# A change to a kernel

A Trainium2 kernel in Tile for eight cores. Each change is traced through the code before it is run; then its result is given, and at the end why.

## The inputs

From the reference program:

~~~python
kernel_name = 'mk_flamingo_gated_d2_seqx_r4_c39691'
~~~

The reference program's inputs, by name, type and shape, before any split over the cores:

~~~text
x: bfloat16 [2, 512, 1024]
ctx_4096: bfloat16 [2, 1024, 1024]
g_xattn: bfloat16 [2]
g_ffn: bfloat16 [2]
L0_xattn_x1_scale: bfloat16 [1]
L0_xattn_x1_zp: bfloat16 [1]
L0_xattn_x2_scale: bfloat16 [1]
L0_xattn_x2_zp: bfloat16 [1]
L0_ffn_W_org: bfloat16 [1024, 1024]
L0_ffn_lora_down: bfloat16 [8, 1024, 64]
L0_ffn_lora_up: bfloat16 [8, 64, 1024]
L0_ffn_lora_keys: bfloat16 [8, 128]
L0_ffn_Wq: bfloat16 [128, 1024]
L1_xattn_Wq: bfloat16 [1024, 1024]
L1_xattn_Wk: bfloat16 [1024, 256]
L1_xattn_Wv: bfloat16 [1024, 256]
L1_xattn_Wo: bfloat16 [1024, 1024]
L1_ffn_gate_w: bfloat16 [1025, 3]
L1_ffn_gate_b: bfloat16 [3]
L1_ffn_w1: bfloat16 [3, 1024, 1024]
L1_ffn_b1: bfloat16 [3, 1024]
L1_ffn_w2: bfloat16 [3, 1024, 1024]
L1_ffn_b2: bfloat16 [3, 1024]
~~~

## The kernel

This version passes the check below. Parts that the changes do not touch are left out, as marked.

~~~python
import contextlib
import math
import numpy as np
import concourse.bass as bass
import concourse.tile as tile
from concourse import mybir
from concourse.libnrt import PhysicalAddress
from concourse.kernels.custom_comms import subchip_allgather
from concourse.kernels.custom_comms.operand import DstId, remote_transfer
F32 = mybir.dt.float32
BF = mybir.dt.bfloat16
U8 = mybir.dt.uint8
# ... lines 13 to 15 left out
AX = mybir.AxisListType
PSUM = bass.MemoryType.PSUM
GROUPS = [list(range(8))]
N_ARMS = subchip_allgather.NODE * (1 if subchip_allgather.plan(4, 0) == subchip_allgather.plan(4, 1) else 4)
D = 1024
KT = 8
HD = 32
VL = int(512 * 0.3)
SHIFT = 66.0
SUM_LO = 1e-30
SUM_HI = 1e32
CH = 256
IN_FLIGHT = 4
def input_shard_spec():
    return {
        "x": ("core_a", ("core_b", "hbm"), None),
        "ctx_4096": ("core_a", None, None),
        "L0_ffn_W_org": (("core_a", "core_b", "hbm"), None),
    }
def kernel(tc, ins, outs):
    nc = tc.nc
    out = outs[0]
    S, V, A, P, T = nc.sync, nc.vector, nc.scalar, nc.gpsimd, nc.tensor
    ident_np = np.eye(128, dtype=np.float32)
    tab = np.zeros((8, 128, 18), np.float32)
    for r in range(8):
        row = (r % 4) * 128 + np.arange(128)
        for R in range(8):
            tab[r, :, R] = float(R // 4 == r // 4)
            tab[r, :, 8 + R] = float(R == 4 * (r // 4))
        tab[r, :, 16] = (row < VL) / (VL * 1024.0)
        tab[r, :, 17] = (row >= VL) / ((512 - VL) * 1024.0)
    ident_d = nc.inline_tensor(ident_np, name="ident_np")
    tab_d = nc.inline_tensor(tab.reshape(8 * 128, 18), name="tab_np")
    ENG = mybir.EngineType
    with contextlib.ExitStack() as es:
        cp = es.enter_context(tc.tile_pool(name="cp", bufs=1))
# ... lines 53 to 61 stand in the diff
        def wide(i):
            return slots[i][:].rearrange("p (k n) -> p k n", k=KT)
        def ld(dst, src, gate=True):
            d = S.dma_start(out=dst, in_=src)
            if gate:
                if len(flight) >= IN_FLIGHT:
                    tc.add_manual_dep(
                        d.ins, flight[-IN_FLIGHT].ins.name,
                        mybir.DependencyInfo(mybir.DependencyClass.Sync, mybir.DependencyReason.DATA),
                        reason="bounded loads in flight")
                flight.append(d)
            return d
        def load_w(slot, ap, interleaved):
            t = wide(slot)
            if interleaved:
                v = ap.rearrange("(n p k) c -> p n k c", n=2, k=4)
                for n in range(2):
                    for k in range(0, 4, 2):
                        ld(t[:, 4 * n + k:4 * n + k + 2, :], v[:, n, k:k + 2])
            else:
                v = ap.rearrange("(k p) c -> p k c", p=128)
                for k in range(0, KT, 2):
                    ld(t[:, k:k + 2, :], v[:, k:k + 2])
            return t
        early = slots[0]
        craw = wide(1)
        q2 = wide(2)
        early2 = slots[3]
        wkv = early[:, 0:4096].rearrange("p (a k n) -> p a k n", a=2, k=KT)
        cT = early[:, 4096:6144].rearrange("p (k n) -> p k n", k=KT)
        lwq = early[:, 6144:7168]
        wTf = early[:, 7168:8192]
        wT = wTf.rearrange("p (k n) -> p k n", k=KT)
        q2u = early2[:, 0:4096].bitcast(U8).rearrange("p (k n) -> p k n", k=KT)
        wo_raw = early2[:, 4096:5120]
        kvo = early2[:, 5120:6144]
        q1b = early2[:, 6144:7168]
        q1u = early2[:, 7168:7680].bitcast(U8)
        sc_bf = cp.tile([128, 8], BF, name="sc_bf")
        x_bf = cp.tile([128, D], BF, name="x_bf")
        def ld_scale(eng, i, nm):
            eng.dma_start(out=sc_bf[:, 4 + i:5 + i], in_=ins[nm][None, :].to_broadcast([128, 1]))
        ld(x_bf[:], ins["x"][0])
        ld_scale(A, 2, "L0_xattn_x2_scale")
        ld_scale(A, 3, "L0_xattn_x2_zp")
        ld_scale(A, 0, "L0_xattn_x1_scale")
        ld_scale(S, 1, "L0_xattn_x1_zp")
        ident = cp.tile([128, 128], BF, name="ident")
        P.dma_start(out=ident[:], in_=ident_d[:, :])
        cv = ins["ctx_4096"][0].rearrange("(k p) n -> p k n", p=128)
        for k in range(KT):
            ld(craw[:, k, :], cv[:, k])
            if k == 5:
                for i, nm in enumerate(("g_xattn", "g_ffn")):
                    ld(sc_bf[:, 2 * i:2 * i + 2], ins[nm][None, :].to_broadcast([128, 2]), gate=False)
        ld(wo_raw[:], ins["L0_ffn_W_org"][:, :])
        for a, nm in enumerate(("L1_xattn_Wk", "L1_xattn_Wv")):
            for k in range(0, KT, 4):
                ld(wkv[:, a, k:k + 4], ins[nm].rearrange("(k p) n -> p k n", p=128)[:, k:k + 4])
        lkeys = cp.tile([8, 128], BF, name="lkeys")
        ld(lkeys[:], ins["L0_ffn_lora_keys"][:, :], gate=False)
        ld(lwq[:], ins["L0_ffn_Wq"][:, :])
        wTall = slots[4][:].rearrange("p (r f) -> p r f", r=8)
        lora = slots[5][:].rearrange("p (a k n) -> p a k n", a=2, k=KT)
        ldv = ins["L0_ffn_lora_down"].rearrange("e (n p k) r -> p n e (k r)", n=2, k=4)
        ldn = lora[:, 0].rearrange("p k n -> p (k n)").rearrange("p (n e k r) -> p n e k r", n=2, e=8, k=4)
        for n in range(2):
            for e in range(0, 8, 4):
                ld(ldn[:, n, e:e + 4].rearrange("p e k r -> p e (k r)"), ldv[:, n, e:e + 4])
        lupv = ins["L0_ffn_lora_up"].rearrange("e r n -> (e r) n").rearrange("(j p) n -> p j n", p=128)
        lup = lora[:, 1].rearrange("p k n -> p (k n)").rearrange("p (j n) -> p j n", j=4)
        for j in range(4):
            ld(lup[:, j], lupv[:, j])
        wq = load_w(6, ins["L1_xattn_Wq"], True)
        gw_bf = cp.tile([128, KT, 3], BF, name="gw_bf")
        ld(gw_bf[:].rearrange("p (n k) c -> p n (k c)", n=2),
           ins["L1_ffn_gate_w"][0:D, :].rearrange("(n p k) c -> p n (k c)", n=2, k=4), gate=False)
        gwl = cp.tile([128, 6], BF, name="gwl")
        ld(gwl[:, 0:3], ins["L1_ffn_gate_w"][D:D + 1, :].to_broadcast([128, 3]), gate=False)
        ld(gwl[:, 3:6], ins["L1_ffn_gate_b"][None, :].to_broadcast([128, 3]), gate=False)
        b1r = cp.tile([24, 128], BF, name="b1r")
        ld(b1r[:], ins["L1_ffn_b1"].rearrange("e (k p) -> (e k) p", p=128), gate=False)
        b2 = cp.tile([3, D], BF, name="b2")
        ld(b2[:], ins["L1_ffn_b2"][:, :], gate=False)
        wqp = wide(7)
        K2 = [cp.tile([128, D], BF, name=f"K2_{u}") for u in range(4)]
        V2 = cp.tile([128, KT, 8, HD + 1], BF, name="V2")
        m4z = [cp.tile([128, 4, 128], BF, name=f"m4z{u}") for u in range(4)]
        Q2 = [cp.tile([128, 4, 128], BF, name=f"Q2_{u}") for u in range(4)]
        Qm = [cp.tile([128, 4, 128], BF, name=f"Qm_{u}") for u in range(4)]
        ones_bf = cp.tile([128, 128], BF, name="ones_bf")
# ... lines 153 to 159 stand in the diff
        V.memset(pay[:], 0.0)
        V.memset(ones_f[:], 1.0)
        for u in range(1, 4):
            V.memset(m4z[u][:], 0.0)
# ... lines 164 to 178 stand in the diff
            ve = sp.tile([128, 1], F32, name="ve")
            V.tensor_scalar(ve[:], mv[:, 1:2], 1e-5, None, ALU.add)
            rstd = sp.tile([128, 1], F32, name="rstd")
            P.tensor_tensor(rstd[:], ve[:], nhalf[:], ALU.pow)
            return mv, rstd
        def neg_mean(mv, rstd):
            nmr = sp.tile([128, 1], F32, name="nmr")
            V.tensor_scalar(nmr[:], mv[:, 0:1], rstd[:], -1.0, ALU.mult, ALU.mult)
# ... lines 187 to 226 stand in the diff
        V.reciprocal(rs[:, 1:2], sc[:, 6:7])
        def quant(k, eng):
            if eng is A:
                A.activation(q2u[:, k, :], craw[:, k, :], AF.Identity, scale=rs[:, 1:2], bias=sc[:, 7:8])
            else:
                P.tensor_scalar(q2u[:, k, :], craw[:, k, :], rs[:, 1:2], sc[:, 7:8], ALU.mult, ALU.add)
        def center(k):
            V.tensor_scalar(q2[:, k, :], q2u[:, k, :], sc[:, 7:8], None, ALU.subtract)
        mv, rstd = stats_end(st)
        quant(0, A)
        quant(1, P)
        V.tensor_copy(sc[:, 4:6], sc_bf[:, 4:6])
        V.reciprocal(rs[:, 0:1], sc[:, 4:5])
        nmr = neg_mean(mv, rstd)
        qa = sp.tile([128, 2], F32, name="qa")
        V.tensor_scalar(qa[:, 0:1], rstd[:], rs[:, 0:1], None, ALU.mult)
        V.tensor_scalar(qa[:, 1:2], nmr[:], rs[:, 0:1], sc[:, 5:6], ALU.mult, ALU.add)
# ... lines 244 to 273 stand in the diff
            g1(k)
        pt = p1.tile([128, KT, 128], BF, name="pt", tag="b1")
        for n in range(2):
            for k in range(4):
                T.transpose(pt[:, 4 * n + k, :], wo_raw[:, n * 512 + k:(n + 1) * 512:4], ident[:])
        A.copy(wT[:], pt[:])
# ... lines 280 to 358 stand in the diff
                    remote_transfer(
                        dst_ids=[DstId(rid=PhysicalAddress.from_phys(w.dst).rid, pnc=PhysicalAddress.from_phys(w.dst).pnc)],
                        dma_engine_mask=w.engines, remote_sem=cc.sems[0].sem, src=kvo, dst=kvs[:, me.rank, :])
# ... lines 362 to 386 stand in the diff
        V.reduce_sum(ls[:], lg[:], axis=AX.X)
        nmx = sp.tile([128, 1], F32, name="nmx")
        V.tensor_reduce(nmx[:], ls[:], AX.X, ALU.max, negate=True)
        ce = sp.tile([128, 8], F32, name="ce")
        cs = sp.tile([128, 1], F32, name="cs")
        A.activation(ce[:], ls[:], AF.Exp, bias=nmx[:], accum_out=cs[:])
        cr = sp.tile([128, 1], F32, name="cr")
        V.reciprocal(cr[:], cs[:])
        cf = sp.tile([128, 4], F32, name="cf")
        for hh in range(2):
            q = slice(64 * hh, 64 * hh + 64)
            V.tensor_scalar(cf[q, :], ce[q, hh:8:2], cr[q, :], None, ALU.mult)
# ... lines 399 to 410 stand in the diff
        w2 = [load_w(4 + e, ins["L1_ffn_w2"][e], False) for e in range(2)]
        def put_k(u, cpy):
            g, a = u // 2, u % 2
            for i in range(2):
                cpy(K2[u][64 * i:64 * i + HD, :].rearrange("p (r c) -> p r c", r=4),
                    kvs[64 * i + 32 * a:64 * i + 32 * a + HD, :, g * 256:(g + 1) * 256])
# ... lines 417 to 444 stand in the diff
        def row_max(u, j, full):
            if full:
                for i in range(2):
                    ps = p2.tile([128, D], F32, name="psM", tag="b2")
                    for n in range(2):
                        T.matmul(ps[:, n * 512:(n + 1) * 512], lhsT=Q2[u][64 * i:64 * i + 64, j, :],
# ... lines 451 to 480 stand in the diff
                for i in range(2):
                    T.matmul(ps[:, i, :], lhsT=K2[u][64 * i:64 * i + 64, kt * 128:(kt + 1) * 128],
                             rhs=Qm[u][64 * i:64 * i + 64].rearrange("p j q -> p (j q)"), start=True, stop=True)
                pts[u, kt] = ap_.tile([128, 2, 512], BF, name="PT")
# ... lines 485 to 491 stand in the diff
                                 rhs=V2[:, kt, 4 * (u // 2) + u % 2 + 2 * i, :], start=kt + i + j == 0,
                                 stop=kt + i + j == KT + 3)
            def divide(u):
                V.tensor_copy(sums[:, u, :], po[u][:, :, HD])
                rc = sp.tile([128, 8], F32, name="rc")
                V.reciprocal(rc[:], sums[:, u, :])
                V.tensor_scalar(rc[:], rc[:], tg[:, 1:2], None, ALU.mult)
                Ous[u] = ap_.tile([128, 8, HD], BF, name="Ou")
                V.tensor_tensor(Ous[u][:], po[u][:, :, 0:HD], rc[:, :, None].to_broadcast([128, 8, HD]), ALU.mult)
            def put_o(u):
                pto = p1.tile([128, 2, 128], BF, name="pto", tag="b1")
                for i in range(2):
                    T.transpose(pto[:, i, :], Ous[u][:, 4 * i:4 * i + 4, :].rearrange("p j d -> p (j d)"), ident[:])
                k0 = 4 * (u // 2) + u % 2
                V.tensor_copy(OT[:, k0:k0 + 3:2, :], pto[:])
            seq = [(u, kt) for u in range(4) for kt in range(KT)]
            for ix, (u, kt) in enumerate(seq):
                scores(u, kt)
                if kt == 1 and u > 0:
                    put_o(u - 1)
                if ix > 0:
# ... lines 513 to 525 stand in the diff
                if u == 3 and kt == 6:
                    wo_part(korder[3:6])
            pv(3, KT - 1)
            divide(3)
            put_o(3)
            wo_part(korder[6:8])
            return ps_o
        ps_o = attention(False, -SHIFT, None)
        okr = sp.tile([128, 2], F32, name="okr")
        V.tensor_reduce(okr[:, 0:1], sums[:].rearrange("p u x -> p (u x)"), AX.X, ALU.min)
        V.tensor_reduce(okr[:, 1:2], sums[:].rearrange("p u x -> p (u x)"), AX.X, ALU.max)
        okf = sp.tile([128, 2], BF, name="okf")
        V.tensor_scalar(okf[:, 0:1], okr[:, 0:1], SUM_LO, None, ALU.is_ge)
        V.tensor_scalar(okf[:, 1:2], okr[:, 1:2], SUM_HI, None, ALU.is_le)
        pok = p1.tile([1, 2], F32, name="pok", tag="b1")
        T.matmul(pok[:], lhsT=ones_bf[:, 0:1], rhs=okf[:], start=True, stop=True)
        okt = sp.tile([1, 1], F32, name="okt")
# ... lines 543 to 555 stand in the diff
        gwlf = cp.tile([128, 6], F32, name="gwlf")
        V.tensor_copy(gwlf[:], gwl[:])
        glg = sp.tile([128, 3], F32, name="glg")
        V.tensor_tensor(glg[:], pgl[:, 0:3], gwlf[:, 3:6], ALU.add)
        V.tensor_copy(pay[0:1, 1, 2:5], glg[0:1, :])
        b1f = cp.tile([128, 24], F32, name="b1f")
        pb = p1.tile([128, 24], BF, name="pb", tag="b1")
        T.transpose(pb[:], b1r[:], ident[0:24, 0:24])
        V.tensor_copy(b1f[:], pb[:])
        gall = cp.tile([8, 8, 8], F32, name="gall")
# ... lines 566 to 580 stand in the diff
            inc = cc.remote_dma_broadcast_einops(gall[:], pay[:, 1, :], remote_sem=cc.sems[0], repeat="R p f -> S p R f")
# ... lines 582 to 588 stand in the diff
        V.tensor_tensor(gb[:, 0:2], gv[:, 0:2], same_b[:, None, :].to_broadcast([128, 2, 8]), ALU.mult)
        V.tensor_tensor(gb[:, 2:5], gv[:, 2:5], first_b[:, None, :].to_broadcast([128, 3, 8]), ALU.mult)
        vts = sp.tile([128, 5], F32, name="vts")
        V.reduce_sum(vts[:], gb[:], axis=AX.X)
        rat = sp.tile([128, 1], F32, name="rat")
        V.tensor_scalar(rat[:], vts[:, 0:1], 1e-8, None, ALU.add)
        V.reciprocal(rat[:], rat[:])
        V.tensor_tensor(rat[:], rat[:], vts[:, 1:2], ALU.mult)
        LG = sp.tile([128, 2, 3], F32, name="LG")
        V.scalar_tensor_tensor(LG[:, 0, :], gwlf[:, 0:3], rat[:], glg[:], ALU.mult, ALU.add)
        V.scalar_tensor_tensor(LG[:, 1, :], gwlf[:, 0:3], rat[:], vts[:, 2:5], ALU.mult, ALU.add)
        nmx2 = sp.tile([128, 1], F32, name="nmx2")
        V.tensor_reduce(nmx2[:], LG[:, 0, :], AX.X, ALU.max, negate=True)
        gs = sp.tile([128, 3], F32, name="gs")
        gsum = sp.tile([128, 1], F32, name="gsum")
        A.activation(gs[:], LG[:, 0, :], AF.Exp, bias=nmx2[:], accum_out=gsum[:])
        gr = sp.tile([128, 1], F32, name="gr")
        V.reciprocal(gr[:], gsum[:])
        V.tensor_scalar(gs[:], gs[:], gr[:], None, ALU.mult)
        v1 = sp.tile([128, 1], F32, name="v1")
        V.tensor_reduce(v1[:], gs[:], AX.X, ALU.max)
        t1 = sp.tile([128, 4], F32, name="t1")
        V.tensor_tensor(t1[:, 0:1], gs[:, 0:1], gs[:, 1:2], ALU.min)
        V.tensor_tensor(t1[:, 1:2], gs[:, 0:1], gs[:, 1:2], ALU.max)
        V.tensor_tensor(t1[:, 2:3], t1[:, 1:2], gs[:, 2:3], ALU.min)
        V.tensor_tensor(t1[:, 3:4], t1[:, 0:1], t1[:, 2:3], ALU.max)
        den = sp.tile([128, 1], F32, name="den")
        V.scalar_tensor_tensor(den[:], v1[:], 1e-8, t1[:, 3:4], ALU.add, ALU.add)
        V.reciprocal(den[:], den[:])
        V.tensor_tensor(den[:], den[:], tg[:, 3:4], ALU.mult)
        wv = sp.tile([128, 2], F32, name="wv")
        V.tensor_tensor(wv[:, 0:1], v1[:], den[:], ALU.mult)
        V.tensor_tensor(wv[:, 1:2], t1[:, 3:4], den[:], ALU.mult)
        gt = sp.tile([128, 3], F32, name="gt")
        V.tensor_tensor(gt[:, 0:1], LG[:, 1, 0:1], LG[:, 1, 1:2], ALU.is_ge)
        V.tensor_tensor(gt[:, 1:2], LG[:, 1, 0:1], LG[:, 1, 2:3], ALU.is_ge)
        V.tensor_tensor(gt[:, 2:3], LG[:, 1, 1:2], LG[:, 1, 2:3], ALU.is_ge)
        rk = sp.tile([128, 3], F32, name="rk")
        V.scalar_tensor_tensor(rk[:, 0:1], gt[:, 0:1], -1.0, gt[:, 1:2], ALU.mult, ALU.subtract)
        V.tensor_scalar(rk[:, 0:1], rk[:, 0:1], 2.0, None, ALU.add)
        V.scalar_tensor_tensor(rk[:, 1:2], gt[:, 0:1], 1.0, gt[:, 2:3], ALU.add, ALU.subtract)
        V.tensor_tensor(rk[:, 2:3], gt[:, 1:2], gt[:, 2:3], ALU.add)
        cgt = sp.tile([128, 2, 3], F32, name="cgt")
        V.tensor_scalar(cgt[:, 0, :], rk[:], 0.0, wv[:, 0:1], ALU.is_equal, ALU.mult)
        V.tensor_scalar(cgt[:, 1, :], rk[:], 1.0, wv[:, 1:2], ALU.is_equal, ALU.mult)
        cg = sp.tile([128, 3], F32, name="cg")
        V.tensor_tensor(cg[:], cgt[:, 0, :], cgt[:, 1, :], ALU.add)
        dg = cp.tile([128, 3, 128], F32, name="dg")
# ... lines 637 to 643 stand in the diff
        cTb = cp.tile([3, 128], BF, name="cTb")
        V.tensor_copy(cTb[:], pcT[:])
        def scale_act(e):
            for fh in range(2):
                q = slice(4 * fh, 4 * fh + 4)
                V.tensor_tensor(acts[e][:, q], acts[e][:, q], crep[:, e, None, :].to_broadcast([128, 4, 128]), ALU.mult)
        scale_act(0)
        scale_act(1)
        up(2, 0)
        up(2, 1)
        scale_act(2)
        oall = wide(7)
        ofin = cp.tile([128, D], BF, name="ofin")
# ... lines 657 to 669 stand in the diff
            S.dma_start(out=ov[:, :, s], in_=oall[:, :, s])
~~~

## The check

Each version is built for the chip and then run in the instruction-level simulator with its race detector on. The run must end, and the outputs must be finite and agree with the reference within bounds. A version can fail by a data race, a semaphore race, a deadlock, NaN or inf, wrong values, a read of memory that it has not written, or a refusal by the build. The simulator fills memory that was never written with NaN and refuses most reads of bytes that still belong to an earlier tile. Tile gives a tile its slot at its first write; tiles of one tag take their slots in the order in which the code first writes them, while other ready work may be reordered; a deadlock over slots is found when the kernel is built.

## Change 1, to the kernel above

~~~diff
--- before.py
+++ after.py
@@ -53,9 +53,11 @@
         xp = es.enter_context(tc.tile_pool(name="xp", bufs=2))
         sp = es.enter_context(tc.tile_pool(name="sp", bufs=2))
         ap_ = es.enter_context(tc.tile_pool(name="attn", bufs=3))
-        p2 = es.enter_context(tc.tile_pool(name="p2", bufs=2, space=PSUM))
-        pm = es.enter_context(tc.tile_pool(name="pm", bufs=1, space=PSUM))
         p1 = es.enter_context(tc.tile_pool(name="p1", bufs=2, space=PSUM))
+        phase = contextlib.ExitStack()
+        gp = phase.enter_context(tc.tile_pool(name="pa", bufs=6, space=PSUM))
+        def bank(name, shape=(128, 512), dtype=F32):
+            return gp.tile(list(shape), dtype, name=name, tag="g")
         es.enter_context(tc.manual_schedule(engines={ENG.PE, ENG.DVE, ENG.Activation, ENG.Pool, ENG.SP}))
         flight = []
         slots = [cp.tile([128, KT * D], BF, name=f"slot{i}") for i in range(8)]
@@ -153,7 +155,7 @@
         ones_f = cp.tile([128, 128], F32, name="ones_f")
         nhalf = cp.tile([128, 1], F32, name="nhalf")
         pay = cp.tile([8, 2, 8], F32, name="pay")
-        junk = cp.tile([128, D], BF, name="junk")
+        junk = x_bf
         V.memset(m4z[0][:], 0.0)
         V.memset(ones_bf[:], 1.0)
         V.memset(nhalf[:], -0.5)
@@ -164,15 +166,19 @@
         for u in range(2):
             for i in range(2):
                 V.memset(Q2[u][64 * i + 32:64 * i + 64], 0.0)
-        A.activation(junk[:, 0:1], ones_f[:, 0:1], AF.Exp)
-        warm = pm.tile([128, 512], F32, name="warm", tag="m2")
-        for _ in range(14):
-            T.matmul(warm[:], lhsT=ones_bf[:], rhs=m4z[0][:].rearrange("p j q -> p (j q)"), start=True, stop=True)
+        A.activation(pay[:, 1, 5:6], ones_f[0:8, 0:1], AF.Exp)
+        warm = bank("warm")
+        def keep_warm(n):
+            for _ in range(n):
+                T.matmul(warm[:], lhsT=ones_bf[:], rhs=m4z[0][:].rearrange("p j q -> p (j q)"), start=True, stop=True)
+        keep_warm(15)
         identf = cp.tile([128, 128], F32, name="identf")
         tabs = cp.tile([128, 18], F32, name="tabs")
         same_b, first_b, vtm = tabs[:, 0:8], tabs[:, 8:16], tabs[:, 16:18]
+        def halves(t):
+            return [t[:, 0:512], t[:, 512:D]]
         def bn(src, st, i):
-            V.bn_stats(st[:, i, :], src[:, i * 512:(i + 1) * 512])
+            V.bn_stats(st[:, i, :], src[i])
         def stats_end(st):
             mv = sp.tile([128, 2], F32, name="mv")
             V.bn_aggr(mv[:], st[:])
@@ -187,40 +193,40 @@
             return nmr
         def normalise(src, mv, rstd, nmr):
             h = xp.tile([128, D], BF, name="h")
-            V.tensor_scalar(h[:, 0:512], src[:, 0:512], mv[:, 0:1], rstd[:], ALU.subtract, ALU.mult)
-            A.activation(h[:, 512:D], src[:, 512:D], AF.Identity, scale=rstd[:], bias=nmr[:])
+            V.tensor_scalar(h[:, 0:512], src[0], mv[:, 0:1], rstd[:], ALU.subtract, ALU.mult)
+            A.activation(h[:, 512:D], src[1], AF.Identity, scale=rstd[:], bias=nmr[:])
             return h
-        def layer_norm(ps, mid=None):
-            xt = xp.tile([128, D], F32, name="xres")
-            st = sp.tile([128, 2, 6], F32, name="st")
-            A.copy(xt[:, 0:512], ps[:, 0:512])
-            bn(ps, st, 0)
+        def layer_norm(ps, st=None):
+            if st is None:
+                st = sp.tile([128, 2, 6], F32, name="st")
+                bn(ps, st, 0)
             bn(ps, st, 1)
             mv, rstd = stats_end(st)
             nmr = neg_mean(mv, rstd)
-            h = normalise(ps, mv, rstd, nmr)
-            A.copy(xt[:, 512:D], ps[:, 512:D])
-            return xt, h, rstd, nmr
+            return normalise(ps, mv, rstd, nmr), rstd, nmr
+        def keep(ps):
+            xt = xp.tile([128, D], F32, name="xres")
+            for n in range(2):
+                A.copy(xt[:, n * 512:(n + 1) * 512], ps[n])
+            return xt
         def transpose_h(h, scale=None):
             hT = xp.tile([128, KT, 128], BF, name="hT")
-            pt = p1.tile([128, KT, 128], BF, name="pt", tag="b1")
             for n in range(2):
+                pt = bank("pt", (128, 4, 128), BF)
                 for k in range(4):
-                    T.transpose(pt[:, 4 * n + k, :], h[:, n * 512 + k:(n + 1) * 512:4], ident[:])
-            if scale is None:
-                V.tensor_copy(hT[:, 0:4, :], pt[:, 0:4, :])
-                A.copy(hT[:, 4:8, :], pt[:, 4:8, :])
-            else:
-                V.tensor_scalar(hT[:, 0:4, :], pt[:, 0:4, :], scale, None, ALU.mult)
-                A.activation(hT[:, 4:8, :], pt[:, 4:8, :], AF.Copy, scale=scale)
+                    T.transpose(pt[:, k, :], h[:, n * 512 + k:(n + 1) * 512:4], ident[:])
+                dst = hT[:, 4 * n:4 * n + 4, :]
+                if n == 0:
+                    V.tensor_copy(dst, pt[:]) if scale is None else V.tensor_scalar(dst, pt[:], scale, None, ALU.mult)
+                else:
+                    A.copy(dst, pt[:]) if scale is None else A.activation(dst, pt[:], AF.Copy, scale=scale)
             return hT
         def residual(ps, xt):
             for n in range(2):
-                s = slice(n * 512, (n + 1) * 512)
-                T.matmul(ps[:, s], lhsT=identf[:], rhs=xt[:, s], start=True, stop=False)
+                T.matmul(ps[n], lhsT=identf[:], rhs=xt[:, n * 512:(n + 1) * 512], start=True, stop=False)
         st = sp.tile([128, 2, 6], F32, name="st")
-        bn(x_bf, st, 0)
-        bn(x_bf, st, 1)
+        bn(halves(x_bf), st, 0)
+        bn(halves(x_bf), st, 1)
         sc = cp.tile([128, 8], F32, name="sc")
         rs = cp.tile([128, 2], F32, name="rs")
         V.tensor_copy(sc[:, 6:8], sc_bf[:, 6:8])
@@ -244,30 +250,37 @@
         V.tensor_scalar(q1u[:], x_bf[:], qa[:, 0:1], qa[:, 1:2], ALU.mult, ALU.add)
         V.tensor_scalar(q1b[:], q1u[:], sc[:, 5:6], None, ALU.subtract)
         q1T = xp.tile([128, KT, 128], BF, name="hT")
-        pt = p1.tile([128, KT, 128], BF, name="pt", tag="b1")
-        for k in range(KT):
-            T.transpose(pt[:, k, :], q1b[:, k * 128:(k + 1) * 128], ident[:])
+        keep_warm(4)
+        pts = []
+        for n in range(2):
+            pts.append(bank("pt", (128, 4, 128), BF))
+            for k in range(4):
+                T.transpose(pts[n][:, k, :], q1b[:, n * 512 + k * 128:n * 512 + (k + 1) * 128], ident[:])
+        keep_warm(2)
         quant(2, A)
         quant(3, P)
         center(0)
-        V.tensor_copy(q1T[:, 0:4, :], pt[:, 0:4, :])
-        A.copy(q1T[:, 4:8, :], pt[:, 4:8, :])
+        V.tensor_copy(q1T[:, 0:4, :], pts[0][:])
+        A.copy(q1T[:, 4:8, :], pts[1][:])
         center(1)
         quant(4, A)
         quant(5, P)
         center(2)
         center(3)
+        V.tensor_copy(sc[:, 0:4], sc_bf[:, 0:4])
+        tg = cp.tile([128, 4], F32, name="tg")
         quant(6, A)
+        A.activation(tg[:], sc[:, 0:4], AF.Tanh)
         quant(7, P)
         P.dma_start(out=identf[:], in_=ident_d[:, :])
         pidg = nc.gpsimd.partition_id()
         P.dma_start(out=tabs[:], in_=tab_d[bass.ds(pidg * 128, 128), :])
         pidt = nc.tensor.partition_id()
         kk = (pidt % 4) * 2
-        ps_a = p2.tile([128, D], F32, name="ps_a", tag="b2")
+        ps_a = [bank("ps_a")[:] for _ in range(2)]
         def g1(k):
             for n in range(2):
-                T.matmul(ps_a[:, n * 512:(n + 1) * 512], lhsT=q1T[:, k, :], rhs=q2[:, k, n * 512:(n + 1) * 512],
+                T.matmul(ps_a[n], lhsT=q1T[:, k, :], rhs=q2[:, k, n * 512:(n + 1) * 512],
                          start=k == 0, stop=k == KT - 1)
         center(4)
         for k in range(5):
@@ -280,79 +293,47 @@
         center(5)
         center(6)
         center(7)
-        g1(5)
-        g1(6)
-        cts = []
+        for k in range(5, 8):
+            g1(k)
         for t in range(2):
             pt = p1.tile([128, KT, 128], BF, name="pt", tag="b1")
             for k in range(KT):
                 T.transpose(pt[:, k, :], craw[:, bass.ds(kk + t, 1), k * 128:(k + 1) * 128].rearrange("p a n -> p (a n)"), ident[:])
             A.copy(cT[:, :, t * 128:(t + 1) * 128], pt[:])
-            if t == 0:
-                g1(7)
-        V.tensor_copy(sc[:, 0:4], sc_bf[:, 0:4])
-        tg = cp.tile([128, 4], F32, name="tg")
-        A.activation(tg[:], sc[:, 0:4], AF.Tanh)
         c1 = cp.tile([128, 1], F32, name="c1")
         V.tensor_scalar(c1[:], tg[:, 0:1], sc[:, 4:5], sc[:, 6:7], ALU.mult, ALU.mult)
         x1 = xp.tile([128, D], F32, name="xres")
         st = sp.tile([128, 2, 6], F32, name="st")
         for n in range(2):
             s = slice(n * 512, (n + 1) * 512)
-            V.scalar_tensor_tensor(x1[:, s], ps_a[:, s], c1[:], x_bf[:, s], ALU.mult, ALU.add)
-        bn(x1, st, 0)
-        bn(x1, st, 1)
+            V.scalar_tensor_tensor(x1[:, s], ps_a[n], c1[:], x_bf[:, s], ALU.mult, ALU.add)
+        bn(halves(x1), st, 0)
+        bn(halves(x1), st, 1)
         with tc.collective(replica_groups=GROUPS, shared_outs=[wTall], sems=1, stream="w") as cc:
             inc = cc.remote_dma_broadcast_einops(wTall, wTf, remote_sem=cc.sems[0], repeat="R p f -> S p R f")
             cc.wait_inc(cc.sems[0], inc, acquire=[wTall])
         wTv = wTall.rearrange("p r (k o) -> p r k o", k=KT)
-        for u in range(3):
-            for i in range(2):
-                P.memset(K2[u][64 * i + 32:64 * i + 64, :], 1.0)
-        mv, rstd = stats_end(st)
-        ps_kv = pm.tile([128, 1024], F32, name="ps_kv", tag="m2")
-        for g in range(2):
-            for k in range(KT):
-                T.matmul(ps_kv[:, g * 256:(g + 1) * 256], lhsT=wkv[:, 0, k, g * 128:(g + 1) * 128],
-                         rhs=cT[:, k, :], start=k == 0, stop=k == KT - 1)
-        for t in range(2):
-            for k in range(KT):
-                T.matmul(ps_kv[:, 512 + t * 256:512 + (t + 1) * 256], lhsT=cT[:, k, t * 128:(t + 1) * 128],
-                         rhs=wkv[:, 1, k, :], start=k == 0, stop=k == KT - 1)
-        nmr = neg_mean(mv, rstd)
-        h1 = normalise(x1, mv, rstd, nmr)
-        h1T = transpose_h(h1, tg[:, 2:3])
-        A.copy(kvo[:], ps_kv[:])
-        pk = p1.tile([128, 8], BF, name="pk", tag="b1")
-        T.transpose(pk[:], lkeys[:], ident[0:8, 0:8])
-        kT = cp.tile([128, 8], BF, name="kT")
-        V.tensor_copy(kT[:], pk[:])
-        phs = p1.tile([128, KT], F32, name="phs", tag="b1")
-        for n in range(2):
-            for k in range(4):
-                T.matmul(phs[:, 4 * n + k:4 * n + k + 1], lhsT=h1[:, n * 512 + k:(n + 1) * 512:4], rhs=ones_bf[:, 0:1],
-                         start=True, stop=True)
-        hs = sp.tile([128, KT], F32, name="hs")
-        V.tensor_copy(hs[:], phs[:])
-        pg = p1.tile([128, KT, 8], F32, name="pg", tag="b1")
-        for n in range(2):
-            for k in range(4):
-                T.matmul(pg[:, 4 * n + k, :], lhsT=lwq[:, n * 512 + k:(n + 1) * 512:4], rhs=kT[:], start=True, stop=True)
-        Gm = cp.tile([128, KT, 8], F32, name="Gm")
-        V.tensor_scalar(Gm[:], pg[:], 1.0 / (512.0 * math.sqrt(128.0)), None, ALU.mult)
-        ps_b = p2.tile([128, D], F32, name="ps_b", tag="b2")
-        residual(ps_b, x1)
-        pl = p1.tile([1, 8], F32, name="pl", tag="b1")
-        for k in range(KT):
-            T.matmul(pl[:], lhsT=hs[:, k:k + 1], rhs=Gm[:, k, :], start=k == 0, stop=k == KT - 1)
-        V.tensor_copy(pay[0:1, 0, :], pl[:])
-        plall = cp.tile([8, 8, 8], F32, name="plall")
-        with tc.collective(replica_groups=GROUPS, shared_outs=[plall[:]], sems=1, stream="s") as cc:
-            inc = cc.remote_dma_broadcast_einops(plall[:], pay[:, 0, :], remote_sem=cc.sems[0], repeat="R p f -> S p R f")
-            cc.wait_inc(cc.sems[0], inc, acquire=[plall[:]])
         kvs = cp.tile([128, 4, 1024], BF, name="kvs")
         with tc.collective(replica_groups=GROUPS, shared_outs=[kvs[:]], sems=2, stream="kv") as cc:
             passed = cc.remote_sem_update_broadcast(cc.sems[1]).ins
+            for u in range(3):
+                for i in range(2):
+                    P.memset(K2[u][64 * i + 32:64 * i + 64, :], 1.0)
+            mv, rstd = stats_end(st)
+            ps_kv = [bank("ps_kv") for _ in range(2)]
+            for g in range(2):
+                for k in range(KT):
+                    T.matmul(ps_kv[0][:, g * 256:(g + 1) * 256], lhsT=wkv[:, 0, k, g * 128:(g + 1) * 128],
+                             rhs=cT[:, k, :], start=k == 0, stop=k == KT - 1)
+            for t in range(2):
+                for k in range(KT):
+                    T.matmul(ps_kv[1][:, t * 256:(t + 1) * 256], lhsT=cT[:, k, t * 128:(t + 1) * 128],
+                             rhs=wkv[:, 1, k, :], start=k == 0, stop=k == KT - 1)
+            A.copy(kvo[:, 0:512], ps_kv[0][:])
+            nmr = neg_mean(mv, rstd)
+            h1 = normalise(halves(x1), mv, rstd, nmr)
+            h1T = transpose_h(h1, tg[:, 2:3])
+            A.copy(kvo[:, 512:1024], ps_kv[1][:])
             for arm in tc.SwitchCoreId([mybir.EngineType.Pool], n=N_ARMS):
                 me = subchip_allgather.plan(4, arm.node_id_4 & 1)[arm.pa.phys]
                 cc.remote_dma_fused([
@@ -362,25 +343,53 @@
                     for w in me.writes])
             cc.wait_inc(cc.sems[0], 16, acquire=[kvs[:]])
             cc.wait_inc(cc.sems[1], passed.remote_sem_inc(), acquire=[kvs[:]])
+        pk = p1.tile([128, 8], BF, name="pk", tag="b1")
+        T.transpose(pk[:], lkeys[:], ident[0:8, 0:8])
+        kT = cp.tile([128, 8], BF, name="kT")
+        V.tensor_copy(kT[:], pk[:])
+        phs = p1.tile([128, KT], F32, name="phs", tag="b1")
+        for n in range(2):
+            for k in range(4):
+                T.matmul(phs[:, 4 * n + k:4 * n + k + 1], lhsT=h1[:, n * 512 + k:(n + 1) * 512:4], rhs=ones_bf[:, 0:1],
+                         start=True, stop=True)
+        hs = sp.tile([128, KT], F32, name="hs")
+        V.tensor_copy(hs[:], phs[:])
+        pg = p1.tile([128, KT, 8], F32, name="pg", tag="b1")
+        for n in range(2):
+            for k in range(4):
+                T.matmul(pg[:, 4 * n + k, :], lhsT=lwq[:, n * 512 + k:(n + 1) * 512:4], rhs=kT[:], start=True, stop=True)
+        Gm = cp.tile([128, KT, 8], F32, name="Gm")
+        V.tensor_scalar(Gm[:], pg[:], 1.0 / (512.0 * math.sqrt(128.0)), None, ALU.mult)
+        pl = p1.tile([1, 8], F32, name="pl", tag="b1")
+        for k in range(KT):
+            T.matmul(pl[:], lhsT=hs[:, k:k + 1], rhs=Gm[:, k, :], start=k == 0, stop=k == KT - 1)
+        V.tensor_copy(pay[0:1, 0, :], pl[:])
+        plall = cp.tile([8, 8, 8], F32, name="plall")
+        with tc.collective(replica_groups=GROUPS, shared_outs=[plall[:]], sems=1, stream="s") as cc:
+            inc = cc.remote_dma_broadcast_einops(plall[:], pay[:, 0, :], remote_sem=cc.sems[0], repeat="R p f -> S p R f")
+            cc.wait_inc(cc.sems[0], inc, acquire=[plall[:]])
         for i in range(2):
             P.memset(K2[3][64 * i + 32:64 * i + 64, :], 1.0)
         P.memset(V2[:, :, :, HD:HD + 1], 1.0)
         for u in range(2, 4):
             for i in range(2):
                 P.memset(Q2[u][64 * i + 32:64 * i + 64], 0.0)
+        ps_b = [bank("ps_b")[:] for _ in range(2)]
         for n in range(2):
             for k in range(KT):
-                T.matmul(ps_b[:, n * 512:(n + 1) * 512], lhsT=h1T[:, k, :], rhs=wTv[:, 4 * n:4 * n + 4, k, :],
-                         start=False, stop=False)
-        pd = p1.tile([128, 4, 128], F32, name="pd", tag="b1")
+                T.matmul(ps_b[n], lhsT=h1T[:, k, :], rhs=wTv[:, 4 * n:4 * n + 4, k, :],
+                         start=k == 0, stop=False)
+        pd = [bank("pd", (128, 2, 128)) for _ in range(2)]
         for j in range(4):
             for n in range(2):
                 for k in range(4):
                     for e in range(2):
-                        T.matmul(pd[64 * e:64 * e + 64, j, :], lhsT=ldn[:, n, 2 * j + e, k, :], rhs=h1T[:, 4 * n + k, :],
+                        T.matmul(pd[j % 2][64 * e:64 * e + 64, j // 2, :], lhsT=ldn[:, n, 2 * j + e, k, :], rhs=h1T[:, 4 * n + k, :],
                                  start=n + k == 0, stop=n + k == 4)
         pc = p1.tile([128, 64], F32, name="pc", tag="b1")
         T.matmul(pc[:], lhsT=ones_f[0:1, :], rhs=plall[0:1].rearrange("p r f -> p (r f)"), start=True, stop=True)
+        for n in range(2):
+            T.matmul(ps_b[n], lhsT=identf[:], rhs=x1[:, n * 512:(n + 1) * 512], start=False, stop=False)
         lg = sp.tile([128, 8, 8], F32, name="lg")
         V.tensor_tensor(lg[:], pc[:].rearrange("p (r e) -> p e r", e=8), same_b[:, None, :].to_broadcast([128, 8, 8]), ALU.mult)
         ls = sp.tile([128, 8], F32, name="ls")
@@ -399,12 +408,20 @@
         hlT = cp.tile([128, 4, 128], BF, name="hlT")
         for j in range(4):
             if j % 2:
-                A.activation(hlT[:, j, :], pd[:, j, :], AF.Copy, scale=cf[:, j:j + 1])
+                A.activation(hlT[:, j, :], pd[1][:, j // 2, :], AF.Copy, scale=cf[:, j:j + 1])
             else:
-                V.tensor_scalar(hlT[:, j, :], pd[:, j, :], cf[:, j:j + 1], None, ALU.mult)
+                V.tensor_scalar(hlT[:, j, :], pd[0][:, j // 2, :], cf[:, j:j + 1], None, ALU.mult)
+        def permute_q(k, eng):
+            for g in range(2):
+                eng.tensor_copy(
+                    wqp[:, k, g * 512:(g + 1) * 512].rearrange("p (j l d) -> p j l d", j=4, l=4),
+                    wq[:, k, g * 512:(g + 1) * 512].rearrange("p (l j d) -> p j l d", j=4, l=4),
+                )
+        for k in range(4):
+            permute_q(k, P)
         for n in range(2):
             for j in range(4):
-                T.matmul(ps_b[:, n * 512:(n + 1) * 512], lhsT=hlT[:, j, :], rhs=lup[:, j, n * 512:(n + 1) * 512],
+                T.matmul(ps_b[n], lhsT=hlT[:, j, :], rhs=lup[:, j, n * 512:(n + 1) * 512],
                          start=False, stop=j == 3)
         wo = load_w(0, ins["L1_xattn_Wo"], False)
         w1 = [load_w(1 + e, ins["L1_ffn_w1"][e], True) for e in range(3)]
@@ -417,28 +434,36 @@
         def put_v(r4, cpy):
             cpy(V2[:, 2 * r4:2 * r4 + 2].rearrange("p t v c -> p (t v) c")[:, :, 0:HD],
                 kvs[:, r4, 512:1024].rearrange("p (x d) -> p x d", d=HD))
-        x2, h2, _, _ = layer_norm(ps_b)
+        permute_q(4, V)
+        permute_q(5, V)
+        h2, _, _ = layer_norm(ps_b)
         put_k(0, P.tensor_copy)
         for r4 in range(4):
             put_v(r4, P.tensor_copy)
         for u in range(1, 4):
             put_k(u, P.tensor_copy)
         h2T = transpose_h(h2)
-        for g in range(2):
-            for k in range(KT):
-                V.tensor_copy(
-                    wqp[:, k, g * 512:(g + 1) * 512].rearrange("p (j l d) -> p j l d", j=4, l=4),
-                    wq[:, k, g * 512:(g + 1) * 512].rearrange("p (l j d) -> p j l d", j=4, l=4),
-                )
-            pq = p1.tile([128, 4, 128], F32, name="pq", tag="b1")
-            for k in range(KT):
+        x2 = keep(ps_b)
+        permute_q(6, V)
+        permute_q(7, V)
+        def q_part(pq, g, k0, k1):
+            for k in range(k0, k1):
                 for j in range(4):
                     T.matmul(pq[:, j, :], lhsT=wqp[:, k, g * 512 + j * 128:g * 512 + (j + 1) * 128], rhs=h2T[:, k, :],
                              start=k + j == 0, stop=k + j == KT + 2)
-            for i in range(2):
-                A.activation(Q2[2 * g][64 * i:64 * i + 32], pq[64 * i:64 * i + 32], AF.Copy, scale=HD ** -0.5)
+        def q_out(pq, g):
+            A.activation(Q2[2 * g][0:32], pq[0:32], AF.Copy, scale=HD ** -0.5)
+            A.activation(Q2[2 * g][64:96], pq[64:96], AF.Copy, scale=HD ** -0.5)
             for i in range(2):
                 A.activation(Q2[2 * g + 1][64 * i:64 * i + 32], pq[64 * i + 32:64 * i + 64], AF.Copy, scale=HD ** -0.5)
+        pq = [p1.tile([128, 4, 128], F32, name="pq", tag="b1") for _ in range(2)]
+        q_part(pq[0], 0, 0, KT)
+        q_out(pq[0], 0)
+        q_part(pq[1], 1, 0, 4)
+        phase.close()
+        phase = contextlib.ExitStack()
+        p2 = phase.enter_context(tc.tile_pool(name="p2", bufs=2, space=PSUM, reuse_waits="tile"))
+        pm = phase.enter_context(tc.tile_pool(name="pm", bufs=2, space=PSUM, reuse_waits="tile"))
         w2.append(load_w(6, ins["L1_ffn_w2"][2], False))
         nms = [cp.tile([128, 4, 2], F32, name=f"nm{u}") for u in range(4)]
         sums = cp.tile([128, 4, 8], F32, name="sums")
@@ -451,30 +476,40 @@
                                  rhs=K2[u][64 * i:64 * i + 64, n * 512:(n + 1) * 512], start=True, stop=True)
                     V.tensor_reduce(nms[u][:, j, i:i + 1], ps[:], AX.X, ALU.max, negate=True)
             else:
-                pool, tag = (p2, "b2") if u == 0 and j % 2 else (pm, "m2")
-                ps = pool.tile([128, 2, 512], F32, name="psM", tag=tag)
                 for i in range(2):
-                    T.matmul(ps[:, i, :], lhsT=Q2[u][64 * i:64 * i + 64, j, :],
+                    ps = pm.tile([128, 512], F32, name="psm", tag="m1")
+                    T.matmul(ps[:], lhsT=Q2[u][64 * i:64 * i + 64, j, :],
                              rhs=K2[u][64 * i:64 * i + 64].rearrange("p (r c) -> p r c", r=4)[:, :, 0:128],
                              start=True, stop=True)
-                V.tensor_reduce(nms[u][:, j, :], ps[:], AX.X, ALU.max, negate=True)
+                    V.tensor_reduce(nms[u][:, j, i:i + 1], ps[:], AX.X, ALU.max, negate=True)
         def put_max(u, shift):
             V.tensor_scalar(m4z[u][:, :, 32:128:64], nms[u][:], shift, None, ALU.add)
             pt = p1.tile([128, 4, 128], F32, name="ptm", tag="b1")
             for j in range(4):
                 T.matmul(pt[:, j, :], lhsT=m4z[u][:, j, :], rhs=ident[:], start=True, stop=True)
             V.tensor_tensor(Qm[u][:], pt[:], Q2[u][:], ALU.add)
+        def stir(t, n):
+            if t is None:
+                t = p1.tile([128, 512], F32, name="stir", tag="b1")
+            for _ in range(n):
+                T.matmul(t[:, 320:448], lhsT=ones_bf[:], rhs=ident[:], start=False, stop=False, skip_group_check=True)
         def attention(full, shift, ps_o):
             OT = xp.tile([128, KT, 128], BF, name="hT")
             for j in range(4):
                 row_max(0, j, full)
+                if not full and j == 1:
+                    q_part(pq[1], 1, 4, KT)
+                    q_out(pq[1], 1)
+                if not full and j > 1:
+                    stir(None, 3)
             put_max(0, shift)
             pts, po, Ous = {}, {}, {}
+            jt = None
             korder = (0, 1, 2, 3, 4, 6, 5, 7)
             def wo_part(ks):
                 for n in range(2):
                     for k in ks:
-                        T.matmul(ps_o[:, n * 512:(n + 1) * 512], lhsT=OT[:, k, :], rhs=wo[:, k, n * 512:(n + 1) * 512],
+                        T.matmul(ps_o[n], lhsT=OT[:, k, :], rhs=wo[:, k, n * 512:(n + 1) * 512],
                                  start=False, stop=k == 7)
             def scores(u, kt):
                 ps = p2.tile([128, 2, 512], F32, name="psS", tag="b2")
@@ -485,7 +520,8 @@
                 A.activation(pts[u, kt][:], ps[:], AF.Exp)
             def pv(u, kt):
                 if kt == 0:
-                    po[u] = p1.tile([128, 8, HD + 1], F32, name="po", tag="b1")
+                    pot = p1.tile([128, 512], F32, name="po", tag="b1")
+                    po[u] = pot[:, 0:8 * (HD + 1)].rearrange("p (x d) -> p x d", d=HD + 1)
                 for i in range(2):
                     for j in range(4):
                         T.matmul(po[u][:, 4 * i + j, :], lhsT=pts[u, kt][:, i, j * 128:(j + 1) * 128],
@@ -513,13 +549,13 @@
                     pv(*seq[ix - 1])
                     if kt == 0:
                         divide(u - 1)
-                if u < 3 and kt in (1, 2, 4, 5):
-                    row_max(u + 1, (1, 2, 4, 5).index(kt), full)
+                if u < 3 and kt in (0, 2, 4, 5):
+                    row_max(u + 1, (0, 2, 4, 5).index(kt), full)
                 if u < 3 and kt == 7:
                     put_max(u + 1, shift)
                 if u == 3 and kt == 2:
                     if ps_o is None:
-                        ps_o = pm.tile([128, D], F32, name="ps_o", tag="m2")
+                        ps_o = [pm.tile([128, 512], F32, name="ps_o", tag="m1")[:] for _ in range(2)]
                     residual(ps_o, x2)
                 if u == 3 and kt == 4:
                     wo_part(korder[0:3])
@@ -543,13 +579,36 @@
         V.reduce_sum(okt[:], pok[:], axis=AX.X)
         oki = sp.tile([1, 1], I32, name="oki")
         V.tensor_copy(oki[:], okt[:])
+        h3 = xp.tile([128, D], BF, name="h")
+        h3T = xp.tile([128, KT, 128], BF, name="hT")
+        x3 = xp.tile([128, D], F32, name="xres")
+        s3 = cp.tile([128, 2], F32, name="s3")
+        def norm3():
+            st = sp.tile([128, 2, 6], F32, name="st")
+            bn(ps_o, st, 0)
+            bn(ps_o, st, 1)
+            mv, rstd = stats_end(st)
+            V.tensor_scalar(s3[:, 1:2], mv[:, 0:1], rstd[:], -1.0, ALU.mult, ALU.mult)
+            V.tensor_scalar(h3[:, 0:512], ps_o[0], mv[:, 0:1], rstd[:], ALU.subtract, ALU.mult)
+            A.activation(h3[:, 512:D], ps_o[1], AF.Identity, scale=rstd[:], bias=s3[:, 1:2])
+            V.tensor_copy(s3[:, 0:1], rstd[:])
+            for n in range(2):
+                pt = p1.tile([128, 4, 128], BF, name="pt", tag="b1")
+                for k in range(4):
+                    T.transpose(pt[:, k, :], h3[:, n * 512 + k:(n + 1) * 512:4], ident[:])
+                (A.copy, V.tensor_copy)[n](h3T[:, 4 * n:4 * n + 4, :], pt[:])
+            for n in range(2):
+                A.copy(x3[:, n * 512:(n + 1) * 512], ps_o[n])
+        norm3()
         n_ok = nc.values_load(oki[:], min_val=0, max_val=256)
         with tc.If(n_ok < 256):
             attention(True, 0.0, ps_o)
-        x3, h3, rstd, nmr = layer_norm(ps_o)
-        h3T = transpose_h(h3)
+            norm3()
+        phase.close()
+        phase = es.enter_context(contextlib.ExitStack())
+        gp = phase.enter_context(tc.tile_pool(name="pc", bufs=6, space=PSUM, reuse_waits="tile"))
         rsum = sp.tile([128, 1], F32, name="rsum")
-        A.activation(junk[:], x3[:], AF.Abs, scale=rstd[:], bias=nmr[:], accum_out=rsum[:])
+        A.activation(junk[:], x3[:], AF.Abs, scale=s3[:, 0:1], bias=s3[:, 1:2], accum_out=rsum[:])
         pgl = p1.tile([128, 4], F32, name="pgl", tag="b1")
         for k in range(KT):
             T.matmul(pgl[:, 0:3], lhsT=h3T[:, k, :], rhs=gw_bf[:, k, :], start=k == 0, stop=k == KT - 1)
@@ -566,15 +625,17 @@
         acts = [cp.tile([128, KT, 128], BF, name=f"aT{e}") for e in range(3)]
         fns = (AF.Tanh, AF.Gelu, AF.Silu)
         def up(e, fh):
-            pp = p1.tile([128, 4, 128], F32, name="pp", tag="b1")
+            pp = bank("pp", (128, 4, 128))
             for f4 in range(4):
                 f = 4 * fh + f4
                 for k in range(KT):
                     T.matmul(pp[:, f4, :], lhsT=w1[e][:, k, f * 128:(f + 1) * 128], rhs=h3T[:, k, :],
                              start=k == 0, stop=k == KT - 1)
+            for f4 in range(4):
+                f = 4 * fh + f4
                 A.activation(acts[e][:, f, :], pp[:, f4, :], fns[e], bias=b1f[:, 8 * e + f:8 * e + f + 1])
         up(0, 0)
-        pst = pm.tile([1, 2], F32, name="pst", tag="m2")
+        pst = p1.tile([1, 2], F32, name="pst", tag="b1")
         T.matmul(pst[:], lhsT=rsum[:], rhs=vtm, start=True, stop=True)
         V.tensor_copy(pay[0:1, 1, 0:2], pst[:])
         with tc.collective(replica_groups=GROUPS, shared_outs=[gall[:]], sems=1, stream="s") as cc:
@@ -582,7 +643,7 @@
             cc.wait_inc(cc.sems[0], inc, acquire=[gall[:]])
         up(0, 1)
         up(1, 0)
-        pgb = pm.tile([128, 512], F32, name="pgb", tag="m2")
+        pgb = p1.tile([128, 512], F32, name="pgb", tag="b1")
         T.matmul(pgb[:, 0:64], lhsT=ones_f[0:1, :], rhs=gall[0:1].rearrange("p r f -> p (r f)"), start=True, stop=True)
         gv = pgb[:, 0:64].rearrange("p (r f) -> p f r", f=8)
         gb = sp.tile([128, 5, 8], F32, name="gb")
@@ -637,7 +698,7 @@
         for e in range(3):
             V.tensor_scalar(dg[:, e, :], identf[:], cg[:, e:e + 1], None, ALU.mult)
         up(1, 1)
-        crep = pm.tile([128, 3, 128], F32, name="crep", tag="m2")
+        crep = bank("crep", (128, 3, 128))
         T.matmul(crep[:], lhsT=ones_f[:], rhs=dg[:], start=True, stop=True)
         pcT = p1.tile([3, 128], F32, name="pcT", tag="b1")
         T.transpose(pcT[:], cg[:], identf[:])
@@ -657,13 +718,12 @@
         ov = out.rearrange("b (r p) n -> p (b r) n", p=128)
         for c in range(D // CH):
             s = slice(c * CH, (c + 1) * CH)
-            pf = p2.tile([128, CH], F32, name="pf", tag="b2")
-            T.matmul(pf[:], lhsT=identf[:], rhs=x3[:, s], start=True, stop=False)
-            T.matmul(pf[:], lhsT=cTb[:], rhs=b2[:, s], start=False, stop=False)
+            pf = bank("pf", (128, CH))
+            T.matmul(pf[:], lhsT=cTb[:], rhs=b2[:, s], start=True, stop=False)
             for e in range(3):
                 for k in range(KT):
                     T.matmul(pf[:], lhsT=acts[e][:, k, :], rhs=w2[e][:, k, s], start=False, stop=e == 2 and k == KT - 1)
-            V.tensor_copy(ofin[:, s], pf[:])
+            V.tensor_tensor(ofin[:, s], pf[:], x3[:, s], ALU.add)
             with tc.collective(replica_groups=GROUPS, shared_outs=[oall[:, :, s]], sems=1, stream="o") as cc:
                 inc = cc.remote_dma_broadcast_einops(oall[:, :, s], ofin[:, s], remote_sem=cc.sems[0], repeat="R p f -> S p R f")
                 cc.wait_inc(cc.sems[0], inc, acquire=[oall[:, :, s]])
~~~

### Trace

1. The hunks in order.
   - Pools: `p2`/`pm` become `pa` (6 banks, tag "g"). `p1` keeps 2.
   - `junk` becomes an alias of `x_bf`.
   - Warm-up writes `pay[:, 1, 5:6]`; `warm` becomes a "g" bank.
   - `bn`, `normalise` and `layer_norm` take two halves. `keep` is split out, and `transpose_h` uses two banks.
   - The transposes for `q1T` and `ps_a` are re-banked, and `tg` with its tanh moves earlier.
   - The kv collective moves before the "s" collective and wraps K/V and h1.
   - The `ps_b` residual comes after the main matmuls. `pd` is split by `j % 2`.
   - `permute_q` is split between Pool and Vector; `q_part` is split in two.
   - `phase.close()`, then `p2` (2 tiles of 2 banks) and `pm` (2 of 1).
   - `row_max` uses one bank per `i`; `stir` is new; `ps_o` is a list.
   - `norm3` runs before the `If` and again inside it.
   - Pool `pc` (6 banks) serves `pp`, `crep`, `pf`; x3 is added on Vector.

2. PSUM space. Phase one is 2 + 6 = 8 banks. Phase two is 2 + 2×2 + 2 = 8. Phase three is 2 + 6 = 8. The Trainium skill's PSUM page gives 8 banks of 2 KiB. The largest "g" tile is 512 fp32, one bank. Space closes.

3. Does tag "g" block in phase one? First writes run: warm g0, pt g1, g2, ps_a g3, g4, ps_kv[0] g5. ps_kv[1] is the seventh and needs g0; the last `keep_warm(2)` stands before `ps_a`, so g0 is free. The h1T `pt` pair takes g1, g2 after the q1T copies. `ps_b` takes g3, g4 after x1 is formed. `pd` takes g5 after the first `kvo` copy and one of g1, g2 after the h1T copies, which precede it on every path. The h2T pair takes the other of g1, g2, then g0 after the second `kvo` copy. No tile waits on a later instruction.

4. Accumulation groups. `ps_b[n]` now begins with `start=k == 0`, then `identf` with `start=False`, then hlT with `stop=j == 3`; each n has its own bank, so one start does not clear the other. In `pd`, j=0 and j=2 share a bank; the j=0 groups end at n+k=4 before j=2 starts, and e=0 and e=1 sit in different quadrants. By the skill's PSUM page a start clears bits, not data, over its bank and quadrants, so the finished j=0 sums survive.

5. The K/V block inside the collective. Activation runs `kvo[:, 0:512]`, the h1 half, the hT half, then `kvo[:, 512:1024]`. Pool runs the K2 memsets, the `pow`, then the fused DMA with `src=kvo`. Does anything before that DMA need kvs? ps_kv needs cT and wkv, and h1 needs the `pow`, which precedes the switch. There is no cycle. Column layout is unchanged: K in 0:512, V in 512:1024.

6. Does moving `passed` open a semaphore race? It used to be sent after the wait on plall; now it precedes that collective. "s" then carries plall and gall with no all-core update between. If both used one counter, could a fast peer's gall increment satisfy a plall wait? Stream "o" carries four collectives back to back in the printed loop with no such update, so consecutive use of a stream is a pattern the code already relies on. How the library assigns semaphores is not printed. This stays a possible fault, not a demonstrated one. kvs itself has no earlier use that an early remote write could spoil.

7. `junk = x_bf`. The last read of x_bf is the x1 `scalar_tensor_tensor`; `junk` is next written by the final Abs, ordered by Tile on the same tile. The warm Exp writes `pay[:, 1, 5:6]` from `ones_f[0:8, 0:1]` after both memsets. It sends e in column 5, while `gv` is read only at 0:2 and 2:5. Harmless.

8. `tg` early. `sc[:, 0:4]` is copied from `sc_bf[:, 0:4]`, loaded on the SP queue after craw block 5; those loads depend on no Vector work. The tanh follows, and `c1` and h1T read tg later. Closed.

9. `permute_q`. Blocks 0 to 3 run on Pool, 4 to 7 on Vector; all operands are SBUF, legal for GpSimd. `q_part(pq[0], 0, 0, KT)` needs all eight and comes after `permute_q(7, V)`. The group begins at k+j=0 and stops at 7+3=KT+2. pq[1] runs k 0..3, then 4..7 after two `row_max` calls that write pm banks, so no start touches its bank between.

10. Do p1 slots block? pq[0] s0, pq[1] s1. `q_out(pq[0], 0)` precedes the first stir, and `q_out(pq[1], 1)` at j=1 precedes both. Stir at j=2 takes s0, `ptm` s0, po[0] s1, ptm(1) s0. At u=1, kt=1: pto takes s0, which ptm(1) left, then po[1] takes s1 after `divide(0)`. The middle and last trips repeat this pattern.

11. The stir itself: `T.matmul(t[:, 320:448], ..., start=False, stop=False, skip_group_check=True)` on a fresh tile. The skill says a matmul without the first flag adds where the bit is set. pq's matmuls set the bits on all 512 columns, so 1.0 is added to finite old sums, never to unwritten memory. Nobody reads the tile. `ptm` starts with `start=True` and overwrites all four blocks. Does the simulator count the add as a read of an earlier tile? The printed lines cannot settle it; the explicit check switch marks the write as one outside a normal group. Values cannot reach an output.

12. pm in attention. Each `row_max` writes two m1 tiles, each reduced at once by Vector. For u=3 no `row_max` runs, so `ps_o` can hold both. With `full`, psM uses p2 and `ps_o` is passed in, so pm is not asked for a third tile. `row_max(1, 0)` at u=0, kt=0 reads Q2[1] and K2[1], both written earlier.

13. `norm3` and xp with two slots. "hT": q1T, h1T, h2T, OT, h3T, then the `If` OT; h3T takes h2T's slot and the second OT takes the first's. "xres": x1, x2, x3; x3 takes x1's, so x2 lives for the second residual. "h": h3 takes h1's. `s3` is in cp and rewritten in the branch; its readers come after. `pt` in p1 follows pok.

14. Tail. "g" order: up(0,0), (0,1), (1,0), (1,1), crep, up(2,0), up(2,1), pf×4. up(2,1) reuses the first slot after its activations; pf follows. `bank` sees the rebound `gp`. `ofin = pf + x3` has one PSUM input, legal on Vector, and replaces the identity matmul exactly in sum.

15. Weighing. No certain fault appears on any schedule. The riskiest new access is the stir's add on a recycled p1 bank; pq's full write and `ptm`'s start close it for values, with a read refusal as the leftover possibility. Second comes the "s" stream without `passed` between. The forecast is a pass with moderate confidence.

Verdict before the run: it passes the check (chance of passing: 68 in 100).

### Result

The version read memory that it had not written, or went out of bounds.

~~~text
concourse.bass_interp.WorkerFailure: Worker process crashed during simulation: 1 (exit code 1), 2 (exit code 1), 3 (exit code 1), 4 (exit code 1), 5 (exit code 1), 6 (exit code 1), 7 (exit code 1), 8 (exit code 1)
Worker 1 raised RuntimeError: Attempt to read data for psum tensor stir_1290 (id: 32) accessed memory that's potentially conflicting with
- pq_1181 (line 459, id: 24)
(The other workers' errors are in this exception's `raised`, and on stderr.)
~~~

## Trying a fix

The message says that reading psum tensor stir_1290 touched bytes still belonging to pq_1181, whose line is 459. Step 11 of the trace asked about this access but left it open. At j == 2, `stir(None, 3)` makes a fresh p1 tile "stir" of tag "b1" in the slot of pq[0]. Its first matmul has `start=False`. The pq matmuls left the written-bits set on columns 320:448, so that matmul adds, reading the old tile's sums. The change's `stir` brought this in. Each new tile needs a first write that overwrites, here a matmul. Both calls pass None and nobody reads the result, so `start=True, stop=True`, as `keep_warm` uses, serves every repeat; `skip_group_check` is then unneeded. The other printed accumulations begin with a start.

~~~diff
--- before.py
+++ after.py
@@ -493,5 +493,5 @@
                 t = p1.tile([128, 512], F32, name="stir", tag="b1")
             for _ in range(n):
-                T.matmul(t[:, 320:448], lhsT=ones_bf[:], rhs=ident[:], start=False, stop=False, skip_group_check=True)
+                T.matmul(t[:, 320:448], lhsT=ones_bf[:], rhs=ident[:], start=True, stop=True)
         def attention(full, shift, ps_o):
             OT = xp.tile([128, KT, 128], BF, name="hT")
~~~

Each stir matmul now overwrites its 128 columns, so no stale bytes are read. The start clears bits only in the stir tile's own bank, where no open group lives: pq[0] and pq[1] are copied out before j == 2. The slot and bank counts do not change. The run stopped early in attention, so a later fault in `norm3`, the pool handover or the "s" stream may still show. None was found, so a pass is likely. Chance of passing: 80 in 100.

The patched version passed the check.

The run confirms that with `start=True, stop=True` the stir no longer reads old bytes; it does not show the version on a chip, where it was not run. The patch cures the fault and adds no wait between engines. It gives up the adding form: a caller that passed its own tile as `t` would have that bank's bits cleared, but the one printed call, reached at j == 2 and at j == 3, passes `None` and so takes a fresh tile.

## Why change 1 failed

The rule is on the Trainium skill's PSUM page: a matmul without the first flag accumulates where `has_written` is set, and an add needs the old contents. Before the change, each printed "b1" tile began with a matmul that had `start=True` or with a transpose, so no recycled bank was added to. The switch `skip_group_check=True` did not exempt the read.

On a chip the sums would land in a tile nobody reads, and the next users of those banks, `ptm` and `po`, begin with `start` true, which clears the bits and overwrites. By the skill page's rules only the checker objects; not run on a chip.

The trace in hindsight. Step 11 reached the right line, worked out that the stir adds onto `pq`'s old sums, and then left it open; step 15 still ranked it as the riskiest access, with a read refusal as the leftover possibility. Step 11 said "the printed lines cannot settle it" and leaned on `skip_group_check=True` as marking a write "outside a normal group". That the switch bears on the read was assumed.

The check as stated refuses most reads of bytes that still belong to an earlier tile, and an add where the bit is set is such a read. Step 10 had already found the slots, so both halves of the answer were in the trace. Step 15's "No certain fault appears on any schedule" fell with it.

Step 11's remark that `ptm` starts with `start=True` protects values only, which is a different question from the read. Step 6's doubt about stream "s" is in lines the patch does not touch, and the patched version passed. Its premise that `passed` "used to be sent after the wait on plall" holds for the order of the lines only: `cc.wait_inc` declares a count, executes nothing by default and holds no engine, so that wait did not hold the send back.

To carry over. When the first write that a change makes into a newly taken PSUM tile is a matmul with `start=False`, find which tile last filled that bank: if its written bits are set on those columns, the add reads another tile's data, even when nobody uses the result.
